# A change to a kernel

A Trainium2 kernel in raw Bass. Each change is traced through the code before it is run; then its result is given, and at the end why.

## The inputs

From the reference program:

~~~python
kernel_name = 'mk_vit_tower_d2_tok_img768_r4_fd49d6'
~~~

The reference program's inputs, by name, type and shape:

~~~text
x: float32 [8, 3, 64, 64]
L0_tok_W0: float32 [64, 48]
L0_tok_b0: float32 [64]
L0_tok_W1: float32 [64, 192]
L0_tok_b1: float32 [64]
L0_tok_W2: float32 [64, 768]
L0_tok_b2: float32 [64]
L0_tok_Wf: float32 [192, 192]
L0_tok_bf: float32 [192]
L0_tok_idx0: int32 [4096]
L0_tok_idx1: int32 [1024]
L0_tok_idx2: int32 [256]
L0_attn_w_in: float32 [576, 192]
L0_attn_w_out: float32 [192, 192]
L0_ffn_router_w: float32 [8, 192]
L0_ffn_w1: float32 [8, 192, 768]
L0_ffn_w2: float32 [8, 768, 192]
L1_attn_W_attn: float32 [192, 576]
L1_attn_b_attn: float32 [576]
L1_attn_P_q: float32 [192, 96]
L1_attn_P_k: float32 [192, 96]
L1_attn_P_v: float32 [192, 96]
L1_attn_W_back: float32 [96, 192]
L1_attn_W_proj: float32 [192, 192]
L1_attn_b_proj: float32 [192]
L1_ffn_Wr: float32 [8, 192]
L1_ffn_W1: float32 [8, 768, 192]
L1_ffn_b1: float32 [8, 768]
L1_ffn_W2: float32 [8, 192, 768]
L1_ffn_b2: float32 [8, 192]
L1_ffn_sW1: float32 [768, 192]
L1_ffn_sb1: float32 [768]
L1_ffn_sW2: float32 [192, 768]
L1_ffn_sb2: float32 [192]
~~~

## The kernel

This version passes the check below. Parts that the changes do not touch are left out, as marked.

~~~python
import concourse.bass as bass
import numpy as np
from concourse import mybir
from contextlib import ExitStack
F32 = mybir.dt.float32
BF16 = mybir.dt.bfloat16
F16 = mybir.dt.float16
I32 = mybir.dt.int32
U32 = mybir.dt.uint32
U8 = mybir.dt.uint8
ALU = mybir.AluOpType
ACT = mybir.ActivationFunctionType
AX = mybir.AxisListType
B, CH, IMG = 8, 3, 64
S, D = 256, 192
T = B * S
P = 128
NT = T // P
DC = D // 2
GP = 16
EMB = 64
H = 12
# ... lines 23 to 25 left out
E, FF = 8, 768
FC = FF // P
# ... lines 28 to 34 left out
    def __init__(self, eng, sem, turn=None, each=0):
        self.eng, self.sem, self.n, self.turn, self.each = eng, sem, 0, turn, each
    def link(self, ins):
        self.n += 1
        ins.then_inc(self.sem, 1)
        self.eng.wait_ge(self.sem, self.n if self.turn is None else self.turn * self.each + self.n)
    def end(self):
        assert self.n == self.each
class Core:
    def __init__(self, nc, ctx):
        self.nc, self.ctx, self.sems, self.kept, self.done = nc, ctx, [], [], []
        self.h = self.sb("h", [P, NT, D], F32)
        self.ident = self.sb("ident", [P, P], F32)
        self.ident16 = self.sb("ident16", [P, P], F16)
        self.identb = self.sb("identb", [P, P], BF16)
# ... lines 50 to 54 left out
    def sb(self, name, shape, dt=F32, ctx=None, side="left"):
        return (ctx or self.ctx).enter_context(self.nc.sbuf_tensor(name, shape, dt, side=side))
    def ps(self, name, shape, dt=F32, ctx=None):
        return (ctx or self.ctx).enter_context(self.nc.psum_tensor(name, shape, dt))
    def sem(self, name):
        self.sems.append(self.nc.alloc_semaphore(name))
        return self.sems[-1]
    def lasting(self, name):
        self.kept.append(self.nc.alloc_semaphore(name))
# ... lines 64 to 71 left out
    def reuse_semaphores(self, last=False):
# ... lines 73 to 77 left out
MATRICES = ("m0_w1", "m0_w2", "m1_w1", "m1_w2", "sh_w1", "sh_w2")
class Weigher:
    def __init__(self, c, a, tag, first, last, ctx, buffers=3, stage=None, places=None, pieces=None, early=0, shared=0):
        self.c, self.a, self.first, self.last = c, a, first, last
# ... lines 82 to 92 left out
        rows, width = src.shape
        return self.places[self.place[n]][0:rows, 0:width], src, self.c.peaks[0:rows, m, e:e + 1]
    def load(self, sp, first=0, last=None):
        for n in range(first, len(self.pieces) if last is None else last):
# ... lines 97 to 99 left out
            dst, src, _ = self.piece(n)
# ... lines 101 to 103 left out
    def total(self, act, n):
        src, _, out = self.piece(n)
        self.wait_staged(act, n)
        act.activation(src, src, ACT.Abs, accum_out=out).then_inc(self.weighed, 1)
# ... lines 108 to 110 left out
        self.c.nc.vector.tensor_reduce(out, src, AX.X, ALU.max, apply_absolute_value=True)\
            .then_inc(self.weighed, 1)
    def in_turn(self, i, q):
        m, e = self.pieces[0][0], bass.ds(i * 2 + q, 1)
        rows, width = self.a[MATRICES[m]].shape[1:]
        return (self.stage[0:rows, q, 0:width], self.a[MATRICES[m]][e].rearrange("e r w -> (e r) w"),
                self.c.peaks[0:rows, m, e])
    def load_turn(self, sp, i):
        for q in range(2):
            if not isinstance(i, int) or i > 0:
                sp.wait_ge(self.weighed, i * 2 + q - 1)
            dst, src, _ = self.in_turn(i, q)
# ... lines 123 to 126 left out
        self.c.nc.vector.tensor_reduce(out, src, AX.X, ALU.max, apply_absolute_value=True)\
# ... lines 128 to 146 left out
class Pieces:
    WIDTH = (2 * FF, FC * D)
# ... lines 149 to 152 left out
    def __init__(self, c, a, ctx):
        self.c, self.a = c, a
        up, down = (2 * E * w for w in self.WIDTH)
        self.room = c.sb("m0_pieces", [P, up + down + 8 * FF], F16, ctx, side="right")
        self.w1 = self.room[:, 0:up].rearrange("p (r w) -> p r w", r=2)
        self.w2 = self.room[:, up:up + down].rearrange("p (r w) -> p r w", r=2)
# ... lines 159 to 167 left out
    def piece(self, n):
        e, down = n // 2, n % 2
        w = self.WIDTH[down]
        dst = (self.w1, self.w2)[down]
# ... lines 172 to 177 left out
        before = [m for m in range(n) if self.PLACE[m] == self.PLACE[n]]
# ... lines 179 to 182 left out
    def frame(self, act):
        ident = self.c.ident
# ... lines 185 to 187 left out
        act.activation(self.minus[:], self.c.ident16[:], ACT.Copy, scale=-1.0).then_inc(self.framed, 1)
# ... lines 189 to 204 left out
    def keep_low(self, act, n, banks):
        src, hi, lo, scale = self.piece(n)
        for i, at, w in self.thirds(n):
            act.wait_ge(self.differed, i + 1)
            act.activation(lo[:, at], banks[i % len(banks)][:, 0:w], ACT.Copy).then_inc(self.lowered, 1)
# ... lines 210 to 213 left out
class Projection:
# ... lines 215 to 221 left out
        self.top = c.sb("a0_top", [P, 8], F32, ctx)
# ... lines 223 to 238 left out
    def whole(self, dve, link, maxima):
        v, col = self.c.nc.vector, self.col
        link(v.tensor_scalar(self.sc[:, 0:2], maxima, 1e-8, 1.0 / QMAX, ALU.max, ALU.mult))
        link(v.reciprocal(self.sc[:, 2:4], self.sc[:, 0:2]))
        v.tensor_scalar(self.win, self.win, col["i_w"][0:DC], MAGIC, ALU.mult, ALU.add)
        link(v.tensor_scalar(self.wof, self.wof, col["i_wo"][0:DC], MAGIC, ALU.mult, ALU.add))
        v.tensor_scalar(self.wi, self.win, MAGIC, None, ALU.subtract)
# ... lines 246 to 252 stand in the diff
    st, sc, top, peak, col, wi = c.stats, proj.sc, proj.top, proj.peak, proj.col, proj.wi
    with ExitStack() as s:
# ... lines 255 to 281 stand in the diff
        sd = c.sb("ln0_sd", [P, 2, B], F32, s)
# ... lines 283 to 285 left out
        pt = c.ps("pt", [P, 4, 512], F32, s)
        po = c.ps("po", [P, 4, 512], F32, s)
        loaded, indexed, gathered1, gathered2 = (
# ... lines 289 to 312 stand in the diff
            return g if g < 4 else BANK[g - 4]
# ... lines 314 to 318 left out
        with nc.Block(no_gpsimd_drain=True) as block:
            @block.sync
            def _(sp):
                sp.dma_start(idx1[:], a["idx1"]).then_inc(indexed, 16)
                sp.dma_start(idx2[:], a["idx2"]).then_inc(indexed, 16)
# ... lines 324 to 329 stand in the diff
                                          (out, zero[:], D)):
                    sp.dma_start(dst[T:T + 2 * P].rearrange("(c p) d -> p c d", p=P),
                                 zeros.unsqueeze(1).to_broadcast([P, 2, width])).then_inc(cleared, 16)
                weigher.load(sp, 0, 6)
# ... lines 334 to 339 stand in the diff
                        sp.dma_start(scratch["qk0"].rearrange("(m p) (b a t) -> m a p b t", p=DC, a=2, t=P)[m, half],
# ... lines 341 to 352 left out
            def _(pool):
                pool.memset(zero[:], 0.0).then_inc(zeroed, 1)
                pool.wait_ge(indexed, 48)
                for j in range(8):
                    pool.indirect_dma_start(g1[:, j, :], None, a["p1"], bass.IndirectOffsetOnAxis(
                        ap=idx1[:, j:j + 1], axis=0)).then_inc(gathered1, 16)
# ... lines 359 to 365 stand in the diff
                            pool.wait_ge(*HOLDS[half * GP + j])
# ... lines 367 to 372 left out
            def _(pe):
# ... lines 374 to 381 stand in the diff
                                                       xn[:, half, b + j, k * DC:(k + 1) * DC], c.ident[:])
                    last.then_inc(xturned, 1)
                def project(i):
                    pe.wait_ge(xlow, 2 * i + 2)
                    for m in range(EACH):
                        n = i * EACH + m
# ... lines 388 to 394 stand in the diff
                                    last = nc.tensor.matmul(po[0:DC, n % 4, :], wi[:, k, m * DC:(m + 1) * DC],
                                                            xs[:, part, k, i * 512:(i + 1) * 512],
                                                            start=(k + part == 0), stop=(k + part == 2))
                        else:
                            for j in range(2):
                                t = 4 * i + 2 * (m - 4) + j
                                for k in range(2):
                                    for part in range(2):
                                        last = nc.tensor.matmul(po[:, n % 4, j * D:(j + 1) * D],
                                                                xs[:, part, k, t * P:(t + 1) * P],
# ... lines 405 to 498 stand in the diff
            @block.scalar
            def _(act):
# ... lines 501 to 509 left out
                def x_copy(g):
# ... lines 511 to 516 left out
                    last.then_inc(copied, 1)
                def take(i, m0, m1):
                    for m in range(m0, m1):
                        n = i * EACH + m
                        act.wait_ge(multiplied, n + 1)
                        if m < 4:
                            act.activation(qk_of(i, m), po[0:DC, n % 4, :].rearrange("p (b t) -> p b t", b=4), ACT.Copy,
                                           scale=1.0 / XS).then_inc(taken, 1)
# ... lines 525 to 561 stand in the diff
                    x_high(g + 1)
# ... lines 563 to 569 stand in the diff
                root(1)
# ... lines 571 to 585 left out
                act.activation(pad[:, 3:6, 0:S], raw[:, 3:6, 0:S], ACT.Identity, bias=magic[:, 1:2]).then_inc(lifted, 1)
                act.wait_ge(lifted, 2)
            @block.vector
            def _(dve):
                v = nc.vector
# ... lines 591 to 610 stand in the diff
                    v.tensor_scalar(rs[:, half], mv[:, half, :, 1], EPS, None, ALU.add).then_inc(spread, 1)
# ... lines 612 to 617 stand in the diff
                    dve.wait_ge(xhigh, g + 1)
                    v.scalar_tensor_tensor(xs[:, 1, :, g * S:(g + 1) * S],
                                           pt[0:DC, bank_of(g), :].rearrange("p (k t) -> p k t", k=2), XS,
# ... lines 621 to 625 left out
                def peaks_of(i, m0, m1):
                    for m in range(m0, m1):
                        dve.wait_ge(taken, i * EACH + m + 1)
                        if m < 4:
                            last = v.tensor_reduce(mx[0:DC, m // 2, 2 * i + m % 2:2 * i + m % 2 + 1], qk_of(i, m),
                                                   AX.XY, ALU.max, apply_absolute_value=True)
                        else:
# ... lines 633 to 650 stand in the diff
                dve.wait_ge(gathered2, 16 * 2)
# ... lines 652 to 677 stand in the diff
# ... lines 678 to 685 left out
                v.tensor_reduce(top[:, 2:5], mx[:], AX.X, ALU.max).then_inc(peaked, 1)
# ... lines 687 to 699 left out
def attention0(c, a, scratch, out, proj, pieces, held):
    nc = c.nc
    RMAX, RABS = bass.bass_isa.ReduceOp.max, bass.bass_isa.ReduceOp.absmax
    sc, top, peak, room, wout, col = proj.sc, proj.top, proj.peak, proj.room, proj.wout, proj.col
    with ExitStack() as s:
# ... lines 705 to 707 left out
        vf = ctx0
# ... lines 709 to 718 left out
        with ExitStack() as s1:
# ... lines 720 to 739 left out
            weigher = Weigher(c, a, "a0n", 0, 4, lent, places=[early_w[:, n, :] for n in range(2)] +
# ... lines 741 to 747 left out
            NR, COUNT, LAST = 6, B * H * 2, 8
# ... lines 749 to 752 left out
            lg, rc, parts, rows, sel = (once[:, places[n]:places[n + 1]] for n in range(5))
            lg = lg.rearrange("p (b h t) -> p b h t", b=B, h=H)
            parts = parts.bitcast(BF16).rearrange("p (b t r h) -> p b t r h", b=B, t=2, r=NR)
            rows = rows[0:NR * H].bitcast(BF16).rearrange("r (b q) -> r b q", b=B)
            sel = sel[0:NR * H].bitcast(BF16).rearrange("r (h q) -> r h q", h=H)
            with ExitStack() as s2:
# ... lines 759 to 763 left out
                def score(pe, n, k, padded=None):
                    g, img = n % 3, k % B
                    if img < PADDED:
                        if img and padded:
                            pe.wait_ge(padded, 2 * img)
                        for qt in range(2):
                            for j in range(4):
                                r0, t0 = 32 * j, img * S
# ... lines 772 to 789 left out
                with nc.Block(no_gpsimd_drain=True) as block:
# ... lines 791 to 819 left out
                    def _(act):
                        def pad_image(img):
                            t0 = img * S
                            for r, name in enumerate(("f_q", "f_k")):
# ... lines 824 to 827 left out
                                act.activation(pad[:, 3 * r:3 * r + 3, t0:t0 + S], part, ACT.Identity,
                                               bias=magic[:, 1:2]).then_inc(padded, 1)
# ... lines 830 to 1001 left out
                measured, peaked, reduced = (c.sem(f"a0c_{n}") for n in ("measured", "peaked", "reduced"))
# ... lines 1003 to 1204 left out
                        def keep(b):
                            act.wait_ge(multiplied, b + 1)
                            act.activation(y[:, b % 2, (b // 2) * 512:(b // 2 + 1) * 512], py[:, b % 4, :],
                                           ACT.Copy).then_inc(ykept, 1)
# ... lines 1209 to 1335 left out
def experts(c, a, scratch, layer, total_d, prepared=None, following=None, back=None, pieces=None):
# ... lines 1337 to 1345 left out
    NV, PARTS = 4, 3
    xn_d = scratch["xn"]
    W = 2 * FF
    with ExitStack() as s:
        xT = c.sb(f"{L}_xT", [P, 3, T], F16, s)
        w1 = c.sb(f"{L}_w1", [P, 2, E * W], F16, s)[:] if layer else pieces.w1
        w2 = c.sb(f"{L}_w2", [P, 2, E * FC * D], F16, s)[:] if layer else pieces.w2
# ... lines 1353 to 1361 left out
        ones = c.sb(f"{L}_ones", [P, P], BF16, s) if layer else None
        xg = c.sb(f"{L}_xg", [P, 2, 2, ROW], F16, s)
        got = (c.sem(f"{L}f_got0"), c.sem(f"{L}f_got1"))
        based = c.sem(f"{L}_based")
# ... lines 1366 to 1579 left out
                    def keep(g):
                        act.wait_ge(turned, g + 1)
                        act.activation(xT[:, :, g * S:(g + 1) * S],
                                       ptx[:, g % 4, 0:3 * S].rearrange("p (k t) -> p k t", k=3), ACT.Copy)\
                           .then_inc(kept_a, 1)
# ... lines 1585 to 1656 left out
                    def keep(g):
                        dve.wait_ge(turned, g + 1)
                        v.tensor_copy(xT[:, :, g * S:(g + 1) * S],
                                      ptx[:, g % 4, 0:3 * S].rearrange("p (k t) -> p k t", k=3)).then_inc(kept_v, 1)
# ... lines 1661 to 1872 left out
                    def add(m):
                        pool.wait_ge(out, m + 1)
                        if m >= 1:
                            pool.wait_ge(stored[(m - 1) % 2], moved((m - 1) // 2, (m - 1) % 2))
                        for j, n in enumerate(columns(m)):
                            pool.indirect_dma_start(
                                total_d, bass.IndirectOffsetOnAxis(ap=token[:, n:n + 1], axis=0),
                                yo[:, m % 2, j, :], None, compute_op=ALU.add).then_inc(stored[m % 2], 16)
# ... lines 1881 to 2082 left out
        self.c, self.a, self.nc, self.pu, self.xT, self.b2, self.ones = c, a, c.nc, pu, xT, b2, ones
        self.stage = c.sb("sh_stage", [P, 2, 2 * FF], F32, ctx)
        self.w1 = c.sb("sh_w1", [P, 2, 2 * FF], F16, ctx)
        self.w2 = c.sb("sh_w2", [P, 2, FC * D], F16, ctx)
# ... lines 2087 to 2094 left out
        self.py = c.ps("sh_py", [P, 2, 512], F32, ctx)
# ... lines 2096 to 2128 left out
        parts = Chain(pool, self.split).link
        bias, mine, own, scale = self.bb[:, 0:D], self.bb[:, D:D + 1], self.bb[:, D + 1:D + 2], self.bb[:, D + 2:]
# ... lines 2131 to 2138 left out
        src, dst, scale = self.matrices[i]
# ... lines 2140 to 2142 left out
        src, dst, scale = self.matrices[i]
# ... lines 2144 to 2199 left out
    def add(self, dve, t):
        h = self.c.h
        dve.wait_ge(self.downed, t + 1)
        self.nc.vector.scalar_tensor_tensor(h[:, t, :], self.py[:, t % 2, 0:D], self.result_unit, h[:, t, :],
                                            ALU.mult, ALU.add).then_inc(self.added, 1)
class Halves:
    WIDTH = (2 * FF, FC * D)
    COUNT, FRONT, RAW, PARTS = 2 * E, 7, 4, 3
# ... lines 2208 to 2210 left out
        self.parts = c.sb("hv_parts", [P, self.PARTS, 2, 2 * FF], F16, ctx)
# ... lines 2212 to 2226 left out
        raw, parts, scale = self.tiles(n)
# ... lines 2228 to 2232 left out
        raw, parts, scale = self.tiles(n)
# ... lines 2234 to 2236 left out
        raw, parts, scale = self.tiles(n)
# ... lines 2238 to 2245 left out
class Folded:
    PARTS = 3
# ... lines 2248 to 2260 left out
        self.top = c.sb("a1_top", [P, 3], F32, ctx)
# ... lines 2262 to 2271 left out
        for dst, name in ((self.wa, "wa"), (self.pm, "pm"), (self.wb, "wb"), (self.wp, "wp"), (self.rowc, "rowc"),
                          (self.mask, "mask")):
# ... lines 2274 to 2276 left out
        rows = DC + m
# ... lines 2278 to 2316 left out
        link = Chain(dve, self.chain).link
# ... lines 2318 to 2343 left out
def attention1(c, a, scratch, weights, back):
    nc = c.nc
    PARTS = 3
    KS = PARTS * HD1
    VW = PARTS * HD1 + 1
    XS, DOWN, ROW = 4096.0, 2.0 ** -22, float(2 ** 15)
    PRODUCTS = ((0, 0), (0, 1), (1, 0))
    GROUPS = H // 4
    wo, rowc, mask, wch, wc1 = weights.wo, weights.rowc, weights.mask, weights.wch, weights.wc1
    vscale, sscale = weights.vscale, weights.sscale
    with ExitStack() as s:
# ... lines 2355 to 2358 left out
        with ExitStack() as s1:
# ... lines 2360 to 2543 left out
            with ExitStack() as s2:
# ... lines 2545 to 2700 left out
                raised, taken, high = ((c.sem(f"a1c_{n}0"), c.sem(f"a1c_{n}1")) for n in ("raised", "taken", "high"))
                mixed, lowered = ([c.sem(f"a1c_{n}{b}") for b in range(4)] for n in ("mixed", "lowered"))
                turns = B // 2
                with nc.Block(no_gpsimd_drain=True) as block:
# ... lines 2705 to 2777 left out
                    def _(dve):
# ... lines 2779 to 2805 left out
                        def turn(i):
                            for img in range(2):
                                v.tensor_copy(vnow[:, img], vp[:, bass.ds(i * 4 + 2 * img, 2), :, :])\
                                 .then_inc(copied, 1)
# ... lines 2810 to 2821 left out
        with ExitStack() as s1:
            cT = c.sb("a1_cT", [DK + 1, T], F32, s1)
            pt = c.ps("a1_ptt", [P, 4, 512], F32, s1)
            py = c.ps("a1_py", [P, 4, 512], F32, s1)
            turned, kept, multiplied, added, oneset, measured = (
                c.sem(f"a1o_{n}") for n in ("turned", "kept", "multiplied", "added", "oneset", "measured"))
            c.retire()
            with nc.Block(no_gpsimd_drain=True) as block:
                @block.tensor
                def _(pe):
                    for g in range(4):
# ... lines 2833 to 2836 left out
                        last.then_inc(turned, 1)
                    pe.wait_ge(oneset, 1)
                    for t in range(NT):
                        pe.wait_ge(kept, t // 4 + 1)
                        if t >= 4:
                            pe.wait_ge(added, t - 3)
# ... lines 2843 to 2845 left out
                def _(act):
                    for g in range(4):
                        act.wait_ge(turned, g + 1)
                        act.activation(cT[0:DK, g * 512:(g + 1) * 512], pt[0:DK, g, :], ACT.Copy).then_inc(kept, 1)
                @block.vector
                def _(dve):
                    nc.vector.memset(cT[DK:DK + 1, :], 1.0).then_inc(oneset, 1)
                    for t in range(NT):
                        dve.wait_ge(multiplied, t + 1)
                        nc.vector.tensor_tensor(c.h[:, t, :], py[:, t % 4, 0:D], c.h[:, t, :], ALU.add)\
                          .then_inc(added, 1)
                        if t >= 1:
                            dve.wait_ge(added, t)
                            nc.vector.bn_stats(c.stats[:, t - 1, :], c.h[:, t - 1, :])
                    dve.wait_ge(added, NT)
                    nc.vector.bn_stats(c.stats[:, NT - 1, :], c.h[:, NT - 1, :]).then_inc(measured, 1)
                    dve.wait_ge(measured, 1)
    return halves
def program(nc, a, out, scratch):
    with ExitStack() as ctx:
# ... lines 2866 to 2868 left out
        with ExitStack() as held:
            proj = Projection(c, a, held)
# ... lines 2871 to 2880 left out
        c.reuse_semaphores(last=True)
def interpolation(n_in, n_out):
    pos = np.clip((np.arange(n_out, dtype=np.float32) + np.float32(0.5)) * np.float32(n_in / n_out)
                  - np.float32(0.5), 0, n_in - 1).astype(np.float32)
    low = np.floor(pos).astype(np.int32)
    high = np.minimum(low + 1, n_in - 1)
    w = pos - low
    m = np.zeros((n_in, n_out), np.float32)
    np.add.at(m, (low, np.arange(n_out)), 1.0 - w)
    np.add.at(m, (high, np.arange(n_out)), w)
    return m
def layout(i):
# ... lines 2893 to 2895 left out
    f["p0"] = x.transpose(2, 3, 0, 1).reshape(4096, B * 3)
    f["p1"] = x.reshape(B, 3, 32, 2, 32, 2).transpose(2, 4, 0, 3, 5, 1).reshape(1024, B * 12)
    f["p2"] = x.reshape(B, 3, 16, 4, 16, 4).transpose(2, 4, 0, 3, 5, 1).reshape(256, B * 48)
# ... lines 2899 to 2912 stand in the diff
    f["w_in"] = i["L0_attn_w_in"].T.reshape(2, DC, 3 * D).transpose(1, 0, 2)
    f["w_out"] = i["L0_attn_w_out"].T.reshape(2, DC, D).transpose(1, 0, 2)
    f["sel6"] = np.broadcast_to(np.tile(np.eye(H), (6, 1))[:, :, None], (6 * H, H, P)).astype(bfloat16)
# ... lines 2916 to 2952 left out
    row = np.arange(P) % 32
# ... lines 2954 to 2974 left out
~~~

## The check

Each version is built for the chip and then run in the instruction-level simulator with its race detector on. The run must end, and the outputs must be finite and agree with the reference within bounds. A version can fail by a data race, a semaphore race, a deadlock, NaN or inf, wrong values, a read of memory that it has not written, or a refusal by the build. The simulator fills memory that was never written with NaN and refuses most reads of bytes that still belong to an earlier tile.

## Change 1, to the kernel above

~~~diff
--- before.py
+++ after.py
@@ -246,7 +246,6 @@
         v.tensor_scalar(self.wout[:], self.wof, MAGIC, None, ALU.subtract).then_inc(self.weighed, 1)
 def embed(c, a, scratch, out, proj, xnT, vf, views, scale_of, weigher):
     nc = c.nc
-    Z = 97
     XS = 4096.0
     EACH = 6
     xn, xs, qk, raw, pad, magic, early, rest = views
@@ -255,27 +254,29 @@
         idx0 = c.sb("idx0", [P, 2, GP], I32, s)
         idx1 = c.sb("idx1", [P, 8], I32, s)
         idx2 = c.sb("idx2", [P, 2], I32, s)
-        f0 = rest[0:48, 0:T].rearrange("p (a b t) -> p a b t", a=2, b=B)
+        lt = rest[:, 0:T].rearrange("p (a b t) -> p a b t", a=2, b=B)
         pixels = 2 * B * GP * CH
         g0 = rest[:, T:T + pixels].rearrange("p (a j f) -> p a j f", a=2, j=GP)
-        r0 = rest[:, T + pixels:T + 2 * pixels].rearrange("p (a b f) -> p a b f", a=2, b=B)
+        r0 = rest[:, T + pixels:T + pixels + 2 * B * EMB].rearrange("p (a b f) -> p a b f", a=2, b=B)
         views_of, at = [], 0
-        for parts, outer, inner in ((P, 8, B * 12), (P, 2, B * 48), (P, B, 8 * 12), (P, B, 2 * 48), (DC, B, P),
-                                    (DC, B, P), (Z, B, D)):
+        for parts, outer, inner in ((P, 8, B * 12), (P, 2, B * 48), (P, B, 8 * 12), (P, B, 2 * 48), (DC, 2, B * 64),
+                                    (DC, B, P)):
             views_of.append(early[0:parts, at:at + outer * inner].rearrange("p (n w) -> p n w", n=outer))
             at += outer * inner
-        g1, g2, r1, r2, f1, f2, z = views_of
-        w0 = c.sb("w0", [EMB, 48], F32, s)
-        w1 = c.sb("w1", [DC, 2, EMB], F32, s)
+        g1, g2, r1, r2, f1, f2 = views_of
+        w0 = c.sb("w0", [EMB, EMB], F32, s)
+        w1 = c.sb("w1", [EMB, 2, DC], F32, s)
         w2 = c.sb("w2", [DC, 8, EMB], F32, s)
-        wf = c.sb("wf", [EMB, 3, D], F32, s)
-        wz = c.sb("wz", [48, D], F32, s)
+        wfe = c.sb("wfe", [P, D], F32, s)
+        wfm = c.sb("wfm", [EMB + 1, D], F32, s)
+        w1f = c.sb("w1f", [DC, 2, D], F32, s)
         zero = c.sb("zero", [P, D], F32, s)
-        bl = c.sb("bl", [EMB, 3], F32, s)
-        bias = c.sb("bias", [Z, D], F32, s)
-        up = c.sb("up", [Z, S], F32, s)
-        o1 = c.sb("o1", [EMB, B * 64], F32, s)
-        o2 = c.sb("o2", [EMB, B * 16], F32, s)
+        bl = c.sb("bl", [P, 2], F32, s)
+        blw = c.sb("blw", [P, 2, P], F32, s)
+        zb = c.sb("zb", [P, D], F32, s)
+        up2 = c.sb("up2", [P, 2, 16], F32, s)
+        seg = c.sb("seg", [P, B, EMB], F32, s)
+        zz = vf[:].rearrange("p (b a) d -> p a b d", a=2)[:, 1]
         most = c.sb("tok_most", [2, 1], F32, s)
         wide = c.sb("tok_wide", [2, P], F32, s)
         mv = c.sb("ln0_mv", [P, 2, B, 2], F32, s)
@@ -289,24 +290,24 @@
             c.sem(n) for n in ("tok_loaded", "tok_indexed", "tok_gathered1", "tok_gathered2"))
         gathered0 = (c.sem("tok_gathered0a"), c.sem("tok_gathered0b"))
         ordered, zeroed, cleared = c.sem("tok_ordered"), c.sem("tok_zeroed"), c.sem("tok_cleared")
-        turned, kept, summed, biased, mixed, zkept, based, hkept, fused, added = (
-            c.sem(n) for n in ("tok_turned", "tok_kept", "tok_summed", "tok_biased", "tok_mixed", "tok_zkept",
-                               "tok_based", "tok_hkept", "tok_fused", "tok_added"))
-        folded, wkept, brow, zset, crossed, widened = (
-            c.sem(f"tok_{n}") for n in ("folded", "wkept", "brow", "zset", "crossed", "widened"))
+        turned, kept, summed, shifted, planted, mixed, zkept, hkept, fused, measured = (
+            c.sem(n) for n in ("tok_turned", "tok_kept", "tok_summed", "tok_shifted", "tok_planted", "tok_mixed",
+                               "tok_zkept", "tok_hkept", "tok_fused", "tok_measured"))
+        folded, wkept, sown, bkept, zset, crossed, widened, raised = (
+            c.sem(f"tok_{n}") for n in ("folded", "wkept", "sown", "bkept", "zset", "crossed", "widened", "raised"))
         chain = c.sem("tok_chain")
         (spread, rooted, normed, xturned, copied, xhigh, xlow, multiplied, taken, peaked, reduced, fixed,
          lifted) = (
             c.sem(f"a0p_{n}") for n in ("spread", "rooted", "normed", "xturned", "copied", "xhigh", "xlow",
                                         "multiplied", "taken", "peaked", "reduced", "fixed", "lifted"))
         put, spaced, warmed = c.sem("a0p_put"), c.sem("a0p_spaced"), c.sem("a0p_warmed")
-        consts = ((c.ident[:], "ident"), (w1[:], "W1"), (w2[:], "W2"), (wf[:], "Wf"), (bl[:], "bl"), (w0[:], "W0"),
-                  (up[:], "up"), (bias[Z - 1:Z, :], "bf"), (c.identb[:], "identb"), (c.ident16[:], "ident16"))
+        consts = ((w1[:], "W1"), (wfm[:], "Wfm"), (c.ident[:], "ident"), (bl[:], "bl"), (wfe[:], "Wfe"), (w0[:], "W0"),
+                  (w2[:], "W2"), (up2[:], "up2"), (c.identb[:], "identb"), (c.ident16[:], "ident16"))
         LOADS = 16 * len(consts)
         tiles = c.h[:].rearrange("p (b a) d -> p a b d", a=2)
         xnT_h = xnT[:].rearrange("p k (b a t) -> p k a b t", a=2, t=P)
         vf_h = vf[:].rearrange("p (b a) d -> p a b d", a=2)
-        BANK = (2, 3, 0, 1)
+        BANK = (1, 2, 3, 0)
         def pair(bank):
             return bank[:, 0:2 * D].rearrange("p (j d) -> p j d", j=2)
         def bank_of(g):
@@ -324,6 +325,10 @@
                 sp.dma_start(idx0[:], a["idx0"]).then_inc(indexed, 16)
                 for dst, name in consts:
                     sp.dma_start(dst, a[name]).then_inc(loaded, 16)
+                for half in range(2):
+                    for rows, first in ((slice(EMB, P), 0), (slice(0, EMB), 1)):
+                        sp.dma_start(lt[rows, half, first:B:2, :], a["up1"][:, half:half + 1, :]
+                                     .to_broadcast([EMB, B // 2, P])).then_inc(raised, 16)
                 proj.load(sp)
                 sp.wait_ge(zeroed, 1)
                 for dst, zeros, width in ((scratch["xn"], zero[:].bitcast(F16), 2 * D), (scratch["h"], zero[:], D),
@@ -334,6 +339,7 @@
                 sp.wait_ge(loaded, LOADS)
                 sp.wait_ge(cleared, 48)
                 sp.wait_ge(zset, 1)
+                sp.wait_ge(raised, 64)
                 for half in range(2):
                     for m in range(4):
                         sp.wait_ge(taken, 2 * half * EACH + m + 1)
@@ -359,7 +365,7 @@
                 for j in range(2):
                     pool.indirect_dma_start(g2[:, j, :], None, a["p2"], bass.IndirectOffsetOnAxis(
                         ap=idx2[:, j:j + 1], axis=0)).then_inc(gathered2, 16)
-                HOLDS = {6: (turned, 4), 10: (summed, 2), 20: (mixed, 4), 24: (turned, 6), 26: (fused, 4)}
+                HOLDS = {6: (turned, 4), 10: (summed, 1), 20: (mixed, 2), 26: (fused, 4)}
                 for half in range(2):
                     for j in range(GP):
                         if half * GP + j in HOLDS:
@@ -374,8 +380,6 @@
                 def turn_rows(g):
                     half, b = g // 4, 2 * (g % 4)
                     pe.wait_ge(normed, 2 * g + 2)
-                    if half:
-                        pe.wait_ge(added, g + 1)
                     for k in range(2):
                         for j in range(2):
                             last = nc.tensor.transpose(pt[0:DC, bank_of(g), k * S + j * P:k * S + (j + 1) * P],
@@ -388,7 +392,7 @@
                         if n >= 4:
                             pe.wait_ge(taken, n - 3)
                         else:
-                            pe.wait_ge(hkept, n + 5)
+                            pe.wait_ge(hkept, n + 1)
                         if m < 4:
                             for k in range(2):
                                 for part in range(2):
@@ -405,94 +409,89 @@
                                                                 wi[:, k, 2 * D:3 * D],
                                                                 start=(k + part == 0), stop=(k + part == 2))
                         last.then_inc(multiplied, 1)
-                def turn_pixels(half):
+                def turn_pixels(half, bank):
                     pe.wait_ge(ordered, 3 + half)
-                    for m in range(2):
-                        if half:
-                            pe.wait_ge(copied, m + 1)
-                        for k in range(4):
-                            last = nc.tensor.transpose(pt[0:48, m, k * P:(k + 1) * P], r0[:, half, 4 * m + k, :],
-                                                       c.ident[:])
-                        last.then_inc(turned, 1)
+                    for m in range(4):
+                        last = nc.tensor.transpose(bank[:, m * P:(m + 1) * P],
+                                                   r0[:, half, 2 * m:2 * m + 2, :].rearrange("p b f -> p (b f)"),
+                                                   c.ident[:])
+                    last.then_inc(turned, 1)
                 def fuse(half, m, bank):
-                    pe.wait_ge(kept, 5 + 2 * half + m // 2)
                     for j in range(2):
-                        last = nc.tensor.matmul(bank[:, j * D:(j + 1) * D], f0[:, half, 2 * m + j, :], wz[:],
+                        b = 2 * m + j
+                        last = nc.tensor.matmul(bank[:, j * D:(j + 1) * D], lt[:, half, b, :], zz[:, b, :],
                                                 start=True, stop=True)
                     last.then_inc(fused, 1)
                 pe.wait_ge(loaded, LOADS)
-                nc.tensor.matmul(po[0:48, 2, 0:D], w0[:], wf[:, 0, :], start=True, stop=True)
-                nc.tensor.matmul(po[Z - 1:Z, 3, 0:D], bl[:, 0:1], wf[:, 0, :], start=True, stop=True)\
+                for k in range(2):
+                    last = nc.tensor.matmul(po[0:DC, 2, k * D:(k + 1) * D], w1[:, k, :], wfm[0:EMB, :],
+                                            start=True, stop=True)
+                last.then_inc(folded, 1)
+                pe.wait_ge(sown, 1)
+                nc.tensor.matmul(po[:, 3, 0:D], blw[:, 0, :], wfe[:], start=True, stop=False)
+                nc.tensor.matmul(po[:, 3, 0:D], blw[0:EMB + 1, 1, :], wfm[:], start=False, stop=True)\
                   .then_inc(folded, 1)
                 pe.wait_ge(ordered, 1)
                 for n in range(2):
                     for k in range(4):
-                        b = 4 * n + k
-                        last = nc.tensor.transpose(pt[0:DC, n, k * P:(k + 1) * P], r1[:, b, :], c.ident[:])
+                        last = nc.tensor.transpose(pt[0:DC, n, (k ^ 1) * P:((k ^ 1) + 1) * P], r1[:, 4 * n + k, :],
+                                                   c.ident[:])
                     last.then_inc(turned, 1)
                 pe.wait_ge(ordered, 2)
                 for n in range(2):
                     for k in range(4):
-                        b = 4 * n + k
-                        last = nc.tensor.transpose(pt[0:DC, 2 + n, k * P:(k + 1) * P], r2[:, b, :], c.ident[:])
+                        last = nc.tensor.transpose(pt[0:DC, 2 + n, k * P:(k + 1) * P], r2[:, 4 * n + k, :], c.ident[:])
                     last.then_inc(turned, 1)
-                pe.wait_ge(kept, 2)
-                for j in range(2):
-                    last = nc.tensor.matmul(po[0:EMB, 0, :], w1[:, j, :], f1[:, :, j * 64:(j + 1) * 64],
-                                            start=(j == 0), stop=(j == 1))
-                last.then_inc(summed, 1)
+                pe.wait_ge(wkept, 1)
+                for m in range(4):
+                    if m % 2 == 0:
+                        pe.wait_ge(kept, m // 2 + 1)
+                    for k in range(2):
+                        last = nc.tensor.matmul(po[:, m // 2, (m % 2) * D:(m % 2 + 1) * D],
+                                                f1[:, k, 2 * m * 64:(2 * m + 2) * 64], w1f[:, k, :],
+                                                start=(k == 0), stop=(k == 1))
+                    if m % 2:
+                        last.then_inc(summed, 1)
                 pe.wait_ge(kept, 4)
                 for j in range(8):
-                    last = nc.tensor.matmul(po[0:EMB, 1, 0:P], w2[:, j, :], f2[:, :, j * 16:(j + 1) * 16],
+                    last = nc.tensor.matmul(po[EMB:P, 2, 0:P], w2[:, j, :], f2[:, :, j * 16:(j + 1) * 16],
                                             start=(j == 0), stop=(j == 7))
                 last.then_inc(summed, 1)
-                pe.wait_ge(wkept, 1)
                 pe.wait_ge(proj.peaked, 1)
-                nc.tensor.transpose(po[0:2, 2, 2 * P:3 * P], top[:, 0:2], c.ident[:]).then_inc(crossed, 1)
-                pe.wait_ge(biased, 2)
+                nc.tensor.transpose(po[0:2, 3, 2 * P:3 * P], top[:, 0:2], c.ident[:]).then_inc(crossed, 1)
+                pe.wait_ge(planted, 2)
+                for n in range(2):
+                    for k in range(4):
+                        r0_, j = EMB * (k % 2), k // 2
+                        last = nc.tensor.matmul(pt[r0_:r0_ + EMB, n, j * D:(j + 1) * D], seg[:, 4 * n + k, :], wfe[:],
+                                                start=True, stop=True)
+                    last.then_inc(mixed, 1)
+                pe.wait_ge(widened, 1)
+                nc.tensor.transpose(po[:, 3, 3 * P:3 * P + 2], wide[:], c.ident[0:2, 0:2]).then_inc(crossed, 1)
+                turn_pixels(0, pt[:, 2])
+                pe.wait_ge(raised, 64)
+                pe.wait_ge(kept, 5)
                 for m in range(4):
-                    for j in range(2):
-                        b = 2 * m + j
-                        nc.tensor.matmul(pt[0:EMB, m, j * D:(j + 1) * D], o1[:, b * 64:(b + 1) * 64], wf[:, 1, :],
-                                         start=True, stop=True)
-                        last = nc.tensor.matmul(pt[EMB:EMB + 16, m, j * D:(j + 1) * D], o2[:, b * 16:(b + 1) * 16],
-                                                wf[:, 2, :], start=True, stop=True)
-                    last.then_inc(mixed, 1)
-                    if m == 0:
-                        pe.wait_ge(widened, 1)
-                        nc.tensor.transpose(po[:, 2, 3 * P:3 * P + 2], wide[:], c.ident[0:2, 0:2])\
-                          .then_inc(crossed, 1)
-                pe.wait_ge(brow, 1)
-                def base(n):
-                    half, m = n // 4, n % 4
-                    if half:
-                        pe.wait_ge(added, m + 1)
-                    else:
-                        pe.wait_ge(zkept, m + 1)
-                    if n == 2:
+                    pe.wait_ge(shifted, m // 2 + 1)
+                    pe.wait_ge(zkept, m // 2 + 1)
+                    if m == 3:
+                        pe.wait_ge(bkept, 1)
                         pe.wait_ge(proj.weighed, 1)
-                    for j in range(2):
-                        last = nc.tensor.matmul(po[:, m, j * D:(j + 1) * D], up[:, half * P:(half + 1) * P],
-                                                z[:, 2 * m + j, :], start=True, stop=True)
-                    last.then_inc(based, 1)
-                for n in range(4):
-                    base(n)
-                turn_pixels(0)
-                for m in range(4):
-                    pe.wait_ge(hkept, m + 1)
                     fuse(0, m, po[:, m])
-                for n in range(4, 8):
-                    base(n)
                 for g in range(4):
                     turn_rows(g)
                 project(0)
-                turn_pixels(1)
+                pe.wait_ge(copied, 1)
+                turn_pixels(1, pt[:, 0])
+                pe.wait_ge(kept, 6)
                 for m in range(4):
-                    if m < 2:
+                    if m < 3:
                         pe.wait_ge(copied, BANK[m] + 1)
                     fuse(1, m, pt[:, BANK[m]])
                 project(1)
                 for g in range(4, 8):
+                    pe.wait_ge(hkept, g + 1)
+                    pe.wait_ge(measured, g + 1)
                     turn_rows(g)
                 project(2)
                 project(3)
@@ -525,37 +524,41 @@
                         else:
                             act.activation(v_of(i, m - 4), pair(po[:, n % 4]), ACT.Copy, scale=1.0 / XS)\
                                .then_inc(taken, 1)
-                def pixels(half):
-                    for m in range(2):
-                        act.wait_ge(turned, 5 + 2 * half + m)
-                        act.activation(f0[:, half, 4 * m:4 * m + 4, :],
-                                       pt[0:48, m, :].rearrange("p (b t) -> p b t", b=4), ACT.Copy).then_inc(kept, 1)
+                def pixels(half, bank):
+                    act.wait_ge(turned, 5 + half)
+                    for first in range(2):
+                        rows = slice(first * EMB, (first + 1) * EMB)
+                        last = act.activation(lt[rows, half, first:B:2, :],
+                                              bank[rows, :].rearrange("p (b t) -> p b t", b=4), ACT.Copy)
+                    last.then_inc(kept, 1)
                 act.wait_ge(zeroed, 1)
                 act.activation(sd[:, 0], zero[:, 0:B], ACT.Sqrt).then_inc(warmed, 1)
                 act.wait_ge(folded, 1)
-                act.activation(wz[:], po[0:48, 2, 0:D], ACT.Copy).then_inc(wkept, 1)
-                for n, dst in enumerate((f1[:, 0:4, :], f1[:, 4:8, :], f2[:, 0:4, :], f2[:, 4:8, :])):
+                act.activation(w1f[:], pair(po[0:DC, 2]), ACT.Copy).then_inc(wkept, 1)
+                for n in range(2):
                     act.wait_ge(turned, n + 1)
-                    act.activation(dst, pt[0:DC, n, :].rearrange("p (b t) -> p b t", b=4), ACT.Copy)\
+                    act.activation(f1[:, :, 4 * n * 64:(4 * n + 4) * 64].rearrange("p k (b t) -> p b k t", t=64),
+                                   pt[0:DC, n, :].rearrange("p (b k t) -> p b k t", k=2, t=64), ACT.Copy)\
                        .then_inc(kept, 1)
                 for n in range(2):
+                    act.wait_ge(turned, n + 3)
+                    act.activation(f2[:, 4 * n:4 * n + 4, :], pt[0:DC, 2 + n, :].rearrange("p (b t) -> p b t", b=4),
+                                   ACT.Copy).then_inc(kept, 1)
+                for n in range(3):
                     weigher.total(act, n)
-                act.wait_ge(zset, 1)
+                for n in range(2):
+                    act.wait_ge(mixed, n + 1)
+                    for first in range(2):
+                        rows = slice(first * EMB, (first + 1) * EMB)
+                        last = act.activation(zz[rows, 4 * n + first:4 * n + 4:2, :], pair(pt[rows, n]), ACT.Copy)
+                    last.then_inc(zkept, 1)
+                def keep(half, m, bank):
+                    act.wait_ge(fused, 4 * half + m + 1)
+                    act.activation(tiles[:, half, 2 * m:2 * m + 2, :], pair(bank), ACT.Copy).then_inc(hkept, 1)
+                pixels(0, pt[:, 2])
                 for m in range(4):
-                    act.wait_ge(mixed, m + 1)
-                    act.activation(z[0:EMB + 16, 2 * m:2 * m + 2, :], pair(pt[0:EMB + 16, m]), ACT.Copy)\
-                       .then_inc(zkept, 1)
-                def keep_base(n):
-                    half, m = n // 4, n % 4
-                    act.wait_ge(based, n + 1)
-                    act.activation(tiles[:, half, 2 * m:2 * m + 2, :], pair(po[:, m]), ACT.Copy).then_inc(hkept, 1)
-                for n in range(4):
-                    keep_base(n)
-                pixels(0)
-                for n in range(2, 4):
-                    weigher.total(act, n)
-                for n in range(4, 8):
-                    keep_base(n)
+                    keep(0, m, po[:, m])
+                weigher.total(act, 3)
                 root(0)
                 for g in (0, 2):
                     x_high(g)
@@ -563,7 +566,9 @@
                     x_copy(g)
                     x_copy(g + 1)
                 take(0, 0, EACH)
-                pixels(1)
+                pixels(1, pt[:, 0])
+                for m in range(4):
+                    keep(1, m, pt[:, BANK[m]])
                 for n in range(4, 6):
                     weigher.total(act, n)
                 take(1, 0, 3)
@@ -591,20 +596,15 @@
                 link = Chain(dve, chain).link
                 def order_pixels(half):
                     dve.wait_ge(gathered0[half], 16 * GP)
-                    v.tensor_copy(r0[:, half].rearrange("p b (j f) -> p b j f", j=GP),
+                    v.tensor_copy(r0[:, half, :, 0:GP * CH].rearrange("p b (j f) -> p b j f", j=GP),
                                   g0[:, half].rearrange("p j (b f) -> p b j f", b=B)).then_inc(ordered, 1)
-                def add(half, m, bank):
-                    n = 4 * half + m
-                    dve.wait_ge(fused, n + 1)
-                    v.tensor_tensor(tiles[:, half, 2 * m:2 * m + 2, :], pair(bank),
-                                    tiles[:, half, 2 * m:2 * m + 2, :], ALU.add).then_inc(added, 1)
-                    dve.wait_ge(added, n + 1)
+                def measure(half, m, bank):
+                    dve.wait_ge(fused, 4 * half + m + 1)
                     for j in range(2):
-                        t = 2 * (2 * m + j) + half
-                        last = v.bn_stats(st[:, t, :], c.h[:, t, :])
-                    return last
-                def normalise(half, last):
-                    link(last)
+                        last = v.bn_stats(st[:, 2 * (2 * m + j) + half, :], bank[:, j * D:(j + 1) * D])
+                    last.then_inc(measured, 1)
+                def normalise(half):
+                    dve.wait_ge(measured, 4 * half + 4)
                     for b in range(B):
                         last = v.bn_aggr(mv[:, half, b, :], st[:, 2 * b + half, :])
                     link(last)
@@ -612,6 +612,8 @@
                     dve.wait_ge(rooted, half + 1)
                     link(v.reciprocal(rs[:, half], sd[:, half]))
                     for b in range(B):
+                        if b % 2 == 0:
+                            dve.wait_ge(hkept, 4 * half + b // 2 + 1)
                         v.tensor_scalar(xn[:, half, b, :], tiles[:, half, b, :], mv[:, half, b, 0:1],
                                         rs[:, half, b:b + 1], ALU.subtract, ALU.mult).then_inc(normed, 1)
                 def x_low(g):
@@ -633,18 +635,20 @@
                             last = v.tensor_reduce(mx[:, 2, 2 * i + m - 4:2 * i + m - 3], v_of(i, m - 4),
                                                    AX.XY, ALU.max, apply_absolute_value=True)
                     return last
-                link(v.memset(z[EMB:Z, :, :], 0.0))
+                v.memset(seg[EMB:P, :, 0:48], 0.0)
                 v.memset(mx[:], 0.0)
                 v.memset(magic[:, 0:1], MAGIC)
                 v.memset(magic[:, 1:2], -MAGIC)
                 v.memset(raw, 0.0)
                 v.memset(c.peaks[:], 0.0).then_inc(zset, 1)
                 dve.wait_ge(loaded, LOADS)
-                dve.wait_ge(folded, 1)
+                v.tensor_copy(blw[:], bl[:].unsqueeze(2).to_broadcast([P, 2, P])).then_inc(sown, 1)
+                v.tensor_copy(seg[0:EMB, :, :], w0[:].unsqueeze(1).to_broadcast([EMB, B, EMB])).then_inc(planted, 1)
+                for half in range(2):
+                    v.tensor_copy(r0[:, half, :, 48:64], up2[:, half:half + 1, :].to_broadcast([P, B, 16]))
+                dve.wait_ge(folded, 2)
+                v.tensor_copy(zb[:], po[:, 3, 0:D]).then_inc(bkept, 1)
                 dve.wait_ge(zset, 1)
-                row = [1, B, D]
-                v.tensor_tensor(z[Z - 1:Z, :, :], po[Z - 1:Z, 3, 0:D].unsqueeze(1).to_broadcast(row),
-                                bias[Z - 1:Z, :].unsqueeze(1).to_broadcast(row), ALU.add).then_inc(brow, 1)
                 dve.wait_ge(gathered1, 16 * 8)
                 v.tensor_copy(r1.rearrange("p b (j f) -> p b j f", j=8),
                               g1.rearrange("p j (b f) -> p b j f", b=B)).then_inc(ordered, 1)
@@ -652,26 +656,32 @@
                 v.tensor_copy(r2.rearrange("p b (j f) -> p b j f", j=2),
                               g2.rearrange("p j (b f) -> p b j f", b=B)).then_inc(ordered, 1)
                 proj.peaks(dve, link)
-                dve.wait_ge(summed, 1)
-                v.tensor_scalar(o1[:], po[0:EMB, 0, :], bl[:, 1:2], None, ALU.add).then_inc(biased, 1)
-                dve.wait_ge(summed, 2)
-                v.tensor_scalar(o2[:], po[0:EMB, 1, 0:P], bl[:, 2:3], None, ALU.add).then_inc(biased, 1)
+                dve.wait_ge(bkept, 1)
+                for n in range(2):
+                    dve.wait_ge(summed, n + 1)
+                    for rows, first in ((slice(0, EMB), 1), (slice(EMB, P), 0)):
+                        last = v.tensor_tensor(zz[rows, 4 * n + first:4 * n + 4:2, :], pair(po[rows, n]),
+                                               zb[rows].unsqueeze(1).to_broadcast([EMB, 2, D]), ALU.add)
+                    last.then_inc(shifted, 1)
+                dve.wait_ge(summed, 3)
+                v.tensor_copy(seg[EMB:P, :, 48:64], po[EMB:P, 2, 0:P].rearrange("p (b t) -> p b t", b=B))\
+                 .then_inc(planted, 1)
                 dve.wait_ge(crossed, 1)
-                link(v.tensor_reduce(most[:], po[0:2, 2, 2 * P:3 * P], AX.X, ALU.max))
+                link(v.tensor_reduce(most[:], po[0:2, 3, 2 * P:3 * P], AX.X, ALU.max))
                 v.tensor_copy(wide[:], most[:].to_broadcast([2, P])).then_inc(widened, 1)
                 dve.wait_ge(crossed, 2)
-                proj.whole(dve, link, po[:, 2, 3 * P:3 * P + 2])
+                proj.whole(dve, link, po[:, 3, 3 * P:3 * P + 2])
                 order_pixels(0)
                 for m in range(4):
-                    last = add(0, m, po[:, m])
-                normalise(0, last)
+                    measure(0, m, po[:, m])
+                normalise(0)
                 for g in range(4):
                     x_low(g)
                 order_pixels(1)
                 x_peak(0)
                 for m in range(4):
-                    last = add(1, m, pt[:, BANK[m]])
-                normalise(1, last)
+                    measure(1, m, pt[:, BANK[m]])
+                normalise(1)
                 peaks_of(0, 0, 3)
                 x_low(4)
                 x_low(5)
@@ -2899,14 +2909,16 @@
     f["idx0"] = i["L0_tok_idx0"].reshape(2, P, GP).transpose(1, 0, 2)
     f["idx1"] = i["L0_tok_idx1"].reshape(64, 2, 8).transpose(1, 0, 2).reshape(P, 8)
     f["idx2"] = i["L0_tok_idx2"].reshape(16, 8, 2).transpose(1, 0, 2).reshape(P, 2)
-    f["W0"] = i["L0_tok_W0"]
-    f["W1"] = i["L0_tok_W1"].T.reshape(2, DC, EMB).transpose(1, 0, 2)
+    f["W0"] = np.concatenate([i["L0_tok_W0"], np.zeros((EMB, 16), np.float32)], 1)
+    f["W1"] = i["L0_tok_W1"].reshape(EMB, 2, DC)
     f["W2"] = i["L0_tok_W2"].T.reshape(8, DC, EMB).transpose(1, 0, 2)
-    f["Wf"] = i["L0_tok_Wf"].T.reshape(3, EMB, D).transpose(1, 0, 2)
-    f["bl"] = np.stack([i["L0_tok_b0"], i["L0_tok_b1"], i["L0_tok_b2"]], 1)
-    f["bf"] = i["L0_tok_bf"][None]
-    f["up"] = np.concatenate([interpolation(64, S), interpolation(16, S), np.zeros((16, S), np.float32),
-                              np.ones((1, S), np.float32)], 0)
+    wf = i["L0_tok_Wf"].T.reshape(3, EMB, D)
+    f["Wfe"] = np.concatenate([wf[0], wf[2]], 0)
+    f["Wfm"] = np.concatenate([wf[1], i["L0_tok_bf"][None]], 0)
+    f["bl"] = np.stack([np.concatenate([i["L0_tok_b0"], i["L0_tok_b2"]]),
+                        np.concatenate([i["L0_tok_b1"], np.ones(1, np.float32), np.zeros(EMB - 1, np.float32)])], 1)
+    f["up1"] = interpolation(64, S).reshape(64, 2, P)
+    f["up2"] = interpolation(16, S).T.reshape(2, P, 16).transpose(1, 0, 2)
     f["ident"] = np.eye(P, dtype=np.float32)
     f["identb"] = np.eye(P, dtype=bfloat16)
     f["ident16"] = np.eye(P, dtype=np.float16)
~~~

### Trace

1. The diff, hunk by hunk.
- `Z` removed.
- Views: `f0` becomes `lt` [128, 2, 8, 128] in `rest`; `r0` widens to 64 columns per image; `f1` becomes [96, 2, 512]; `z` goes. New tiles `wfe`, `wfm`, `w1f`, `blw`, `zb`, `up2`, `seg`; `zz` is a view of the odd tiles of `vf`.
- Semaphores: new `shifted`, `planted`, `measured`, `sown`, `bkept`, `raised`; gone `biased`, `based`, `added`, `brow`. `consts` reordered; `BANK` = (1, 2, 3, 0).
- SP: four DMAs of `up1` into `lt` on `raised`, and a wait for 64.
- Pool: `HOLDS` thresholds.
- PE: `turn_rows` loses the `added` wait; `project` waits `hkept` n+1.
- PE: new `turn_pixels`, `fuse`, folding matmuls in `po` banks 2 and 3, `summed` matmuls in `po` banks 0 to 2, mixing matmuls in `pt` banks 0, 1; new waits before `turn_rows(4..7)`.
- ACT: `pixels`, `w1f`/`f1`/`f2` copies, `zz` copies, `keep` reading the fuse banks.
- DVE: `add` replaced by `measure`, which runs `bn_stats` on the PSUM bank; `normalise` waits `hkept`; `seg`, `blw`, `r0` tail, `zb`, `zz` writes; `top` traffic moved to `po` bank 3.
- `layout`: new arrays.

2. Semaphore counts. `turned`: 2 + 2 + one per `turn_pixels` = 6; ACT waits 1, 2, 3, 4, then `5 + half`. `kept`: 2 (f1) + 2 (f2) + 2 (pixels) = 6; PE waits 1, 2, 4, 5, 6. `folded` 2, `summed` 3, `mixed` 2, `shifted` 2, `zkept` 2, `planted` 2, `fused` 8, `hkept` 8, `measured` 8, `raised` 4 × 16 = 64. `consts` still has 10 entries, `LOADS` = 160. `HOLDS` asks (turned, 4), (summed, 1), (mixed, 2), (fused, 4); each is reachable, since `fuse(0, ·)` needs only gathers 0 to 15, issued before index 20. Every wait has enough increments from a single engine.

3. Is every byte of `lt`, `r0`, `seg`, `zz` written before its read? `lt`: the DMA fills rows 64:128 of even images and rows 0:64 of odd images; `pixels` fills rows 0:64 of even (`first` = 0) and 64:128 of odd. The transpose of `r0[:, half, 2m:2m+2, :]` puts image 2m on partitions 0:64 and 2m+1 on 64:128, which matches. `r0` columns 0:48 come from `order_pixels`, 48:64 from the `up2` copy, earlier on DVE. `seg`: rows 0:64 from `w0`, rows 64:128 by memset (0:48) and the copy from `po[EMB:P, 2]` (48:64). `zz`: DVE writes rows 0:64 of odd images and 64:128 of even; ACT the complement. The `k ^ 1` swap in the `r1` transposes puts the odd image first in `f1`, so it lands on partitions 0:64 of `po`, as the DVE loop expects. Coverage is complete.

4. Accumulation groups in `po[:, m // 2]`. For m = 0: k = 0 start, k = 1 stop at columns 0:192; then m = 1 at 192:384. The first group ends before the second start, so clearing the bank's bits harms nothing. Bank 3's bias group: first matmul with start, second over 65 rows without; output on 128 partitions both times. Sound.

5. Early bank reuse. `po` bank 2: ACT copies `w1f`, incrementing `wkept`; PE waits `wkept` 1 before the later `w2` matmuls into `po[EMB:P, 2]`. Bank 3: DVE copies `zb` (`bkept`), and the transpose of `top` into bank 3 waits `proj.peaked`, raised by `proj.peaks` later on DVE; that method is left out. `pt` banks 0, 1 are rewritten by mixing after `kept` 4; bank 2 by `turn_pixels(0)` likewise. `fuse(0, 0)` into `po` bank 0 waits `shifted` 1; m = 2 into bank 2 follows `planted` 2; m = 3 waits `bkept` and `proj.weighed`. These close.

6. The readers of the fuse banks. PE: `fuse` ends with `last.then_inc(fused, 1)`. ACT:
`act.wait_ge(fused, 4 * half + m + 1)`
`act.activation(tiles[...], pair(bank), ACT.Copy).then_inc(hkept, 1)`.
DVE:
`dve.wait_ge(fused, 4 * half + m + 1)`
`v.bn_stats(st[...], bank[:, j * D:(j + 1) * D])`.
By hand, half 0: m = 0, both wait `fused` ≥ 1 and both read `po` bank 0, columns 0:384, partitions 0:128; m = 1, ≥ 2, bank 1; m = 3, ≥ 4, bank 3. Half 1: `fused` ≥ 5..8, `pt` banks 1, 2, 3, 0, the same bank for both engines each time.

7. Does anything order `keep` against `measure`? `measure` waits only on `fused`. DVE's first wait on `hkept` stands in `normalise`, after all four `measure` calls and the `measured` wait. Before `measure(0, 0)`, DVE waits on `crossed` and `gathered0`, neither raised by ACT after `keep`. ACT's `keep` waits only on `fused`; nothing on ACT waits `measured`. In the passing code ACT read the bank after `based`, PE waited `hkept` before `fuse`, and only DVE read the fused result; the two reads were thus separated. Now both engines are released by the same increment onto the same bank and all four quadrants. The Trainium skill, PSUM — Partial Sum Buffer, states that two different engines on one bank and quadrant at once raise the collision error, ScalarE read with VectorE read included, and that colliding readers get wrong data. This is a kernel with hand-placed semaphores, so no wait is added for it. The pair is an unordered PSUM bank conflict, first at `po` bank 0.

8. A second place: bank 3 and bank 2 before that. ACT reads `po` bank 2 (`w1f`) while DVE reads bank 3 (`zb`): different banks. PE writes bank 2 (`w2` matmuls) while DVE reads banks 0, 1: different banks. ACT reads `pt` banks 0, 1 for `zz` while PE writes `pt` bank 2. No earlier conflict appears.

9. Later reuse, briefly. `project(0)` writes `po` bank n after `hkept` n+1; DVE's `measure` reads precede `x_low`, which `project` awaits through `xlow`. `turn_rows(4..7)` waits `hkept` and `measured` g+1 for bank `BANK[g-4]`. `turn_pixels(1)` into `pt` bank 0 waits `copied` 1; `fuse(1, 3)` into bank 0 follows `kept` 6. ACT's `v_of` writes into `vf` against `zz` reads: `take(0)` and `take(1)` follow `fuse(0)`, but `fuse(1)` still reads the odd tiles of `vf`; `v_of` is left out, so which tiles it writes is not decided here.

10. Legality. Matmul outputs at partitions 0 and 64 with 64 columns, widths 192 and 128 within a bank; `tensor_tensor` has one PSUM input and `zb[rows]` on matching partitions; `bn_stats` reading PSUM is a DVE read. No space total can be formed from the printed lines.

11. Weighing. Counts, coverage and layout agree. The fault in step 7 has no ordering on any schedule: ACT's `keep` and DVE's `measure` read one PSUM bank on the same `fused` value. It is met at `fused` = 1 on `po` bank 0, ahead of any value comparison. The forecast is a data race of the PSUM bank-conflict kind.

Verdict before the run: it fails with a data race (chance of passing: 14 in 100).

### Result

The version failed with a data race.

~~~text
PsumBankConflict: PSUM bank conflict (core 0): Activation READ(po) and the earlier DVE READ(po) both use PSUM bank 4, partitions 0-31, and nothing orders them: the earlier instruction is DVE instruction #32 and engine Activation is only synchronized with DVE instructions through #30.
Prior Instruction I-788 : DVE BNStats out=[dt.float32@stats_set+12:[[96, 128], [1, 6]]] in=[dt.float32@po_set+192:[[2048, 128], [1, 192]]]  update:S[tok_measured]++1
Current Instruction I-608 : ACT Activation wait:S[tok_fused]>=1 out=[dt.float32@h_set:[[3072, 128], [384, 2], [1, 192]]] in=[dt.float32@po_set:[[2048, 128], [1, 384]], 0, 1, 0] func=ActivationFunctionType.Copy  update:S[tok_hkept]++1
~~~

## Trying a fix

Step 7: Activation I-608 (`keep`) and DVE I-788 (`measure`) read bank 4, `po` bank 0, on `fused` alone. ACT must also wait for `measured`; `hkept` then covers both readers. The shared `keep` also mends half 1 in `pt`.

~~~diff
--- before.py
+++ after.py
@@ -555,4 +555,5 @@
                 def keep(half, m, bank):
                     act.wait_ge(fused, 4 * half + m + 1)
+                    act.wait_ge(measured, 4 * half + m + 1)
                     act.activation(tiles[:, half, 2 * m:2 * m + 2, :], pair(bank), ACT.Copy).then_inc(hkept, 1)
                 pixels(0, pt[:, 2])
~~~

`measure` raises `measured` once per bank, in the order `keep` uses, so counts 1 to 8 are reachable. DVE waits on `hkept` only in `normalise`, after the four `measure` calls, so no printed cycle arises; half 1 needs only ACT work placed before its `keep`. Bank reuse after `hkept` now follows both reads. The remaining risk is a hidden fault in left-out lines, such as `v_of` against `zz`, or wrong values. Chance of passing: 80 in 100.

The patched version passed the check.

The message named only half 0; the run shows that, with the added `measured` wait, no conflict is left in either half and there is no deadlock; the patched version was not run on a chip. It cures the fault: some order between the two readers is needed, and this supplies one; `measure` waiting on `hkept` instead would be another, so ACT need not be the engine that waits. It gives up the overlap of `keep` with `measure` on one bank, which the rule forbids in any case. PE's `pe.wait_ge(measured, g + 1)` is now implied by `hkept`. The forecast's risk at `v_of`, and its claim that half 1 needs only earlier ACT work, rested on left-out lines: `x_peak(0)` stands before the `measure` calls of half 1 and its body is not printed.

## Why change 1 failed

The deciding rule is in the Trainium skill, PSUM — Partial Sum Buffer: two engines on one bank and 32-partition quadrant at once raise a collision error, reads against reads included. Before the change, PE waited `hkept` before `fuse`, and only DVE read the fused result. By the same page, a chip is harmed whenever the reads overlap: status 1004 and mostly wrong data for the readers.

The trace in hindsight. Step 7 decided it. Step 5 says "`pt` banks 0, 1 are rewritten by mixing after `kept` 4; bank 2 by `turn_pixels(0)` likewise", which holds. Step 2 is false in "Every wait has enough increments from a single engine": `loaded` (160) and `raised` (64) come from DMA completions. Steps 5 (`proj.peaks`) and 9 (`v_of`) rested on left-out lines. The patched version leaves `zz` and `v_of` alone and passes the simulator, so the checker found no race where step 9 had its doubt. The trace named no second fault.

To carry over. When a change to a kernel with hand-placed semaphores lets two engines access one PSUM bank and quadrant, reads included, check that some wait, direct or through other engines, orders one access after the completion of the other. A shared wait on the producer's semaphore does not order two readers of one bank and quadrant.
